# Two graph-convolution layers and a chunked selective state-space scan with residual

A Trainium2 kernel in raw Bass, and a series of changes to it. Each change is traced through the code, then its result is given.

Adjacency blocks stream through a ring of SBUF slots while PE forms the layer products and the vector engine sums rows for the degree scaling. The second part walks slots `g` from `FIRST_SLOT` to `LAST_SLOT`; each of 16 chunks has its stages at fixed offsets from slot 16k, and its sixteen state scans fill slots 16k to 16k + 15. PE writes the small chunk products named in `misc` through the one buffer `misc_ps`, counted by `misc_full` and `misc_free` in the order of the list `misc`. The vector engine scans into rotating `hs` buffers, the activation engine saves the last column and evaluates the functions, Pool multiplies by the C rows, and PE sums the states into `y_ps`. Explicit semaphore waits order all engines and DMAs.

## The inputs

The reference program's inputs, by name, type and shape:

~~~text
x: float32 [8192, 128]
adj: float32 [8192, 8192]
L0_gnn_W: float32 [128, 128]
L0_gnn_b: float32 [128]
L1_gnn_gcn_w: float32 [128, 128]
L1_gnn_gcn_b: float32 [128]
L1_gnn_ln_g: float32 [128]
L1_gnn_ln_b: float32 [128]
L1_gnn_w_in: float32 [128, 512]
L1_gnn_conv_w: float32 [256, 4]
L1_gnn_conv_b: float32 [256]
L1_gnn_w_xp: float32 [256, 40]
L1_gnn_w_dt: float32 [8, 256]
L1_gnn_b_dt: float32 [256]
L1_gnn_A_log: float32 [256, 16]
L1_gnn_D_skip: float32 [256]
L1_gnn_w_out: float32 [256, 128]
~~~

## The kernel

This version passes the check below. Parts that the changes do not touch are left out, as marked.

~~~python
import itertools
from contextlib import ExitStack
import concourse.bass as bass
from concourse import mybir
P = 128
N = 8192
F = 128
DI = 256
DS = 16
RANK = 8
HALVES = DI // P
STRIP = 1024
NS = N // STRIP
TPS = STRIP // P
BJ = 256
JT = BJ // P
NB = N // BJ
BPS = STRIP // BJ
BLOCK = JT * STRIP
MM = 512
RING = 7
RING_A = RING + 1
RING_C = 5
T = 512
NCH = N // T
ARENA = 25 * STRIP + T + 8
CPS = STRIP // T
CT = T // P
NBC = 2 * DS
RANKS = NBC
LOW = 2 * NBC
KP = LOW + NBC
KD = KP + RANK
CONV = 4
LN_EPS = 1e-5
DEG_EPS = 1e-9
HSB = 10
AHEAD = 12
KEPT = 1
DEGREE = 1
GCN, BIAS, STATS, AGGREGATE, NORMALISE = -24, -23, -22, -18, -17
TRANSPOSE, XZ, SILU, DBC, SPLIT = -13, -12, -8, -7, -6
DT, SOFTPLUS, WEIGHTED_U = -5, -4, -3
QSUM, NSUM = (9, 9, 9, 7), 6
LOAD_X1, SKIP, GATE, OUT, RESIDUAL, STORE = 22, 20, 21, 30, 31, 32
PJ = 2 * JT
S1B = 3
CSB = 3
SPARED = 3
F32 = mybir.dt.float32
F32R = mybir.dt.float32r
ALU = mybir.AluOpType
ACT = mybir.ActivationFunctionType
def pass_a_order(i):
    lower, upper = list(range(BPS * i)), list(range(BPS * (i + 1), NB))
    total, products = len(lower) + len(upper), len(lower)
    return [(lower if (n + 1) * products // total > n * products // total else upper).pop(0) for n in range(total)]
def chunk_at(g, stage):
    k, n = divmod(g - stage, DS)
    return k if n == 0 and 0 <= k < NCH else None
def build(nc, adj, x, w0t, b0, gcn_w, gcn_b, ln_g, ln_b, w_in, conv_rows, conv_b, w_x, w_dt, b_dt, a_log, d_skip,
          w_out, ident_in, out):
    x1_dram = nc.dram_tensor("x1_scratch", (P, N // P * F), F32, kind="Internal").ap()
    lower0_dram = nc.dram_tensor("lower0_scratch", (P, N), F32, kind="Internal").ap()
    c_dram = nc.dram_tensor("c_scratch", (NCH, DS * T), F32, kind="Internal").ap()
    upper1_dram = nc.dram_tensor("upper1_scratch", (P, N), F32, kind="Internal").ap()
    loads = [("A", i, s) for i in range(NS) for s in pass_a_order(i)]
    loads += [("B", i, s) for i in reversed(range(NS)) for s in reversed(range(BPS * (i + 1), NB))]
    pairs_of = {k: list(range((k // CPS + 1) * BPS // 2)) for k in range(NCH)}
    for k in (2, 3):
        pairs_of[k] = pairs_of[k][BPS // 2:] + pairs_of[k][:BPS // 2]
    loads += [("C", k, p) for k in (2, 3) for p in pairs_of[k][:BPS // 2]]
    loads += [("C", k, p) for k in (0, 1) for p in pairs_of[k]]
    loads += [("C", k, p) for k in (2, 3) for p in pairs_of[k][BPS // 2:]]
    loads += [("C", k, p) for k in range(4, NCH) for p in pairs_of[k]]
    load_at = {key: q for q, key in enumerate(loads)}
    slot_of, turn_of, last_in_slot = [], [], []
    for phase, _, _ in loads:
        slot = (slot_of[-1] + 1) % {"A": RING_A, "B": RING, "C": RING_C}[phase] if slot_of else 0
        earlier = [q for q, other in enumerate(slot_of) if other == slot]
        last_in_slot.append(earlier[-1] if earlier else None)
        turn_of.append(len(earlier) + 1)
        slot_of.append(slot)
    adds_at, blocks_at = {}, {}
    adds = blocks = 0
    for i in range(NS):
        for n, s in enumerate(pass_a_order(i)):
            adds += n > 0
            adds_at[load_at["A", i, s]] = adds + (n == 0)
            if s < BPS * i:
                blocks += 1
                blocks_at[load_at["A", i, s]] = blocks
        adds += BPS
    adds_per_strip = NB - 1
    assert adds == NS * adds_per_strip
    pieces_at = {}
    pieces = 0
    for q, (phase, i, _) in enumerate(loads):
        if phase == "B" and i < NS - 2:
            pieces += JT
            pieces_at[q] = pieces
        elif phase != "A":
            blocks += 1
            blocks_at[q] = blocks
    FIRST_SLOT, LAST_SLOT = GCN, DS * (NCH - 1) + STORE + 1
    slots = list(range(FIRST_SLOT - 1, LAST_SLOT))
    products = {g: [] for g in slots}
    units = {k: [(k, p, j) for p in pairs_of[k] for j in range(PJ)] for k in range(NCH)}
    ahead = BPS // 2 * PJ
    products[FIRST_SLOT - 1] = units[2][:ahead] + units[3][:ahead] + units[0]
    rest = units[1] + units[2][ahead:] + units[3][ahead:] + [unit for k in range(4, NCH) for unit in units[k]]
    handover = {0: FIRST_SLOT}
    end = DS * (NCH - 1) + GCN - 1
    n, due = 0, 0.0
    for g in range(FIRST_SLOT, end):
        due += (len(rest) - n - due) / (end - g) if g > DBC else n < len(units[1])
        while due >= 1 - 1e-6 and n < len(rest):
            k, p, j = rest[n]
            last = (p, j) == (pairs_of[k][-1], PJ - 1)
            if k > 3 and g < handover.get(k - 2, end) or last and g + 2 < DS * (k - S1B) + GCN + 6:
                break
            products[g].append(rest[n])
            n, due = n + 1, due - 1
            if last:
                handover[k] = g + 2
                assert g + 2 <= DS * k + GCN
    assert n == len(rest)
    block_end = {load_at["C", k, p]: g for g in slots for k, p, _ in products[g]}
    misc = []
    for g in range(FIRST_SLOT, LAST_SLOT):
        for stage, kinds in ((GCN, ["gcn"]), (OUT, ["out"]), (TRANSPOSE, ["tr"]), (XZ, ["xz0"]), (XZ + 1, ["xz1"]),
                             (XZ + 2, ["xz2"]), (XZ + 3, ["xz3"]), (DBC, ["dbc"]), (DT, ["dt0"]),
                             (DT + 1, ["dt1"])):
            k = chunk_at(g, stage)
            if k is not None:
                misc += [(kind, k) for kind in kinds]
    misc_at = {key: m for m, key in enumerate(misc)}
    with ExitStack() as ctx:
        def sb(name, shape, dt=F32):
            return ctx.enter_context(nc.sbuf_tensor(name, shape, dt))
        def sem(name):
            return ctx.enter_context(nc.semaphore(name))
        ring = sb("ring", [P, RING, BLOCK])
        diag_h1 = sb("diag_h1", [P, BPS * BLOCK])
        diag = diag_h1[:, :].rearrange("p (b c) -> p b c", b=BPS)
        h1 = diag_h1[:, 0:N]
        arena_offset = nc.sbuf_base
# ... lines 148 to 153 left out
        def work(cols):
            top[0] += cols
            assert top[0] <= ARENA
            return arena[:, top[0] - cols:top[0]]
# ... lines 158 to 168 left out
        def work2(*dims):
            size = 1
            for d in dims:
                size *= d
            v = work(size)
            if len(dims) == 2:
                v = v.rearrange("p (a b) -> p a b", a=dims[0])
            return v
# ... lines 177 to 218 left out
        ps = ctx.enter_context(nc.psum_tensor("ps", [P, 8, MM], F32))
# ... lines 220 to 295 left out
        NORM_C = 2 * NS
        block = ctx.enter_context(nc.Block())
        def tile_of(h, t):
            return h[:, t * F:(t + 1) * F]
        def rows(v, n):
            return v.rearrange("p (t f) -> p t f", t=n)
        def halves(v):
            return v.rearrange("p (h c) -> p h c", c=MM)
        def piece_of(blk, a):
            return blk.rearrange("p (c a m) -> p a c m", c=CPS, a=JT)[:, a]
        def slot_block(slot):
            return ring[:, slot, :] if slot < RING else eighth
        def misc_of(kind, k):
            return misc_ps
        def evacuated(eng, kind, k):
            eng.wait_ge(misc_free, misc_at[kind, k] + 1)
        QUADS = DS // 4
        QUAD_CHUNKS = NCH - SPARED
        def sums(k, n):
            if k < QUAD_CHUNKS:
                return QUADS * k + n // 4 + 1
            return QUADS * QUAD_CHUNKS + DS // 2 * (k - QUAD_CHUNKS) + n // 2 + 1
        weight_loads = [
            (ident[:, :], ident_in), (w0t_sb[:, :], w0t), (b0_sb[:, :], b0.to_broadcast([P, F])),
            (gw_sb[:, :], gcn_w), (gb_sb[:, :], gcn_b.to_broadcast([P, F])),
            (ln_sb[:, 0:1], ln_g), (ln_sb[:, 1:2], ln_b), (w_in_sb[:, :], w_in),
            (w_conv[:, :, :], conv_rows.to_broadcast([P, CONV * DI]).rearrange("p (k d) -> p k d", k=CONV)), (cols_sb[:, 0, :], conv_b), (cols_sb[:, 1, :], b_dt),
            (cols_sb[:, 2, :], d_skip), (a_sb[:, :, :], a_log), (wo_sb[:, :, :], w_out),
        ]
        weight_loads += [(wx_sb[:, :, r:r + NBC], w_x[:, :, RANK:RANK + NBC]) for r in (0, LOW)]
        for r in (RANKS, RANKS + RANK, KP):
            weight_loads += [(wx_sb[:, :, r:r + RANK], w_x[:, :, 0:RANK]), (wdt_sb[r:r + RANK, :], w_dt)]
        n_weights = len(weight_loads)
        @block.sync
        def _(sp):
            def load(q):
                _, i, s = loads[q]
                old = last_in_slot[q]
                if old is not None:
                    if old in adds_at:
                        sp.wait_ge(adds_done, adds_at[old])
                    if old in blocks_at:
                        sp.wait_ge(blocks_done, blocks_at[old])
                    if old in pieces_at:
                        sp.wait_ge(lo_ready, pieces_at[old])
                    sp.wait_ge(ring_in[slot_of[q]], 16 * (turn_of[q] - 1))
                if loads[q][0] == "C":
                    strip, c = divmod(i, CPS)
                    rows_in = adj[2 * s:2 * s + 2, strip, :, c * JT * T:(c + 1) * JT * T]
                    sp.dma_start(slot_block(slot_of[q]).rearrange("p (s a) -> p s a", s=2),
                                 rows_in.rearrange("s p a -> p s a")).then_inc(ring_in[slot_of[q]], 16)
                else:
                    sp.dma_start(slot_block(slot_of[q]), adj[s, i]).then_inc(ring_in[slot_of[q]], 16)
            for i in range(NS):
                for s in pass_a_order(i):
                    load(load_at["A", i, s])
                for b in range(BPS):
                    if i:
                        sp.wait_ge(adds_done, adds_per_strip * i)
                        sp.wait_ge(diag_done, i)
                        sp.wait_ge(diag_in[b], 16 * i)
                    sp.dma_start(diag[:, b, :], adj[BPS * i + b, i]).then_inc(diag_in[b], 16)
            first_c = load_at["C", 2, pairs_of[2][0]]
            for q in range(load_at["B", NS - 2, NB - 1], first_c):
                load(q)
            q = first_c
            for g in slots:
                pair = (g + 4) // 2
                if g % 2 == 0 and 0 <= pair < NCH * DS // 2:
                    k, n = divmod(2 * pair, DS)
                    if pair == 0:
                        sp.wait_ge(s1_ready, 2)
                    sp.wait_ge(c_out, 16 * (k + 1))
                    if pair >= CSB:
                        sp.wait_ge(mult_done, 2 * (pair - CSB) + 2)
                        sp.wait_ge(c_in[pair % CSB], 16 * (pair // CSB))
                    sp.dma_start(csb[pair % CSB], c_dram[k:k + 1, n * T:(n + 2) * T].rearrange("a (n t) -> a n t", n=2)
                                 .to_broadcast([P, 2, T])).then_inc(c_in[pair % CSB], 16)
                while q < len(loads) and block_end.get(last_in_slot[q], g) <= g:
                    load(q)
                    q += 1
            assert q == len(loads)
        @block.gpsimd
        def _(pool):
            nc.gpsimd.memset(wdt_sb[:, :], 0.0).then_inc(cleared, 1)
            nc.gpsimd.memset(wx_sb[:, :, RANKS:LOW], 0.0).then_inc(cleared, 1)
            nc.gpsimd.memset(ones[:, :], 1.0).then_inc(consts_done, 1)
            nc.gpsimd.memset(minus_half[:, :], -0.5).then_inc(consts_done, 1)
            nc.gpsimd.memset(state[:, :, :], 0.0).then_inc(consts_done, 1)
            pool_steps = itertools.count(1)
            def norm_scale(m, cols):
                pool.wait_ge(base_ready, m + 1)
                if m == 0:
                    pool.wait_ge(consts_done, 3)
                else:
                    pool.wait_ge(norm_ready, m)
                nc.gpsimd.tensor_scalar(nmr[:, 0:cols], mv[:, 0:cols, 0], -1.0, None, ALU.mult)
                nc.gpsimd.tensor_scalar(base[:, 0:cols], mv[:, 0:cols, 1], LN_EPS, None, ALU.add)\
                    .then_inc(pool_step, 1)
                pool.wait_ge(pool_step, next(pool_steps))
                nc.gpsimd.tensor_tensor(rstd[:, 0:cols], base[:, 0:cols], minus_half[:, 0:cols], ALU.pow)\
                    .then_inc(pow_done, 1)
                pool.wait_ge(pow_done, m + 1)
                nc.gpsimd.tensor_tensor(nmr[:, 0:cols], nmr[:, 0:cols], rstd[:, 0:cols], ALU.mult)\
                    .then_inc(norm_ready, 1)
            def degree_scale(m):
                pool.wait_ge(base_ready, m + 1)
                pool.wait_ge(consts_done, 3)
                pool.wait_ge(norm_ready, m)
                nc.gpsimd.tensor_tensor(rstd[:, :], base[:, :], minus_half[:, :], ALU.pow).then_inc(pow_done, 1)
            for i in range(NS):
                norm_scale(2 * i, TPS)
                degree_scale(2 * i + 1)
            for n in range(NS):
                norm_scale(2 * NS + n, TPS)
            for g in range(FIRST_SLOT, LAST_SLOT):
                k = chunk_at(g, AGGREGATE)
                if k is not None:
                    norm_scale(3 * NS + k, CT)
                k = chunk_at(g, WEIGHTED_U)
                if k is not None:
                    if k >= 2:
                        pool.wait_ge(dbu_done, DS * (k - 1))
                    pool.wait_ge(dt_ready, k + 1)
                    pool.wait_ge(u_ready, k + 1)
                    nc.gpsimd.tensor_tensor(w[k % 2], dt[k % 2], u[k % 2], ALU.mult).then_inc(w_ready, 1)
                k = chunk_at(g, GATE)
                if k is not None:
                    pool.wait_ge(y_free, HALVES * (k + 1))
                    pool.wait_ge(sz_ready, k + 1)
                    nc.gpsimd.tensor_tensor(yg, yg, sz[k % 2], ALU.mult).then_inc(yg_ready, 1)
                if 0 <= g < NCH * DS:
                    buf = hs[g % HSB]
                    pool.wait_ge(state_saved, g + 1)
                    pool.wait_ge(c_in[g // 2 % CSB], 16 * (g // (2 * CSB) + 1))
                    c_row = csb[g // 2 % CSB][:, g % 2:g % 2 + 1, :].to_broadcast([P, HALVES, T])
                    nc.gpsimd.tensor_tensor(buf, buf, c_row, ALU.mult).then_inc(mult_done, 1)
                    k, n = divmod(g, DS)
                    if k < QUAD_CHUNKS and n % 4 == 2 and n >= 6:
                        q = g // 4 - 1
                        pool.wait_ge(quad_in, 16 * (q - k + 1))
# ... lines 437 to 451 left out
        def _(dve):
            steps = [0]
            def step(ins):
                steps[0] += 1
                ins.then_inc(dve_step, 1)
                dve.wait_ge(dve_step, steps[0])
            powers = [0]
            def tile_stats(tiles, first=0):
                for t, v in enumerate(tiles, first):
                    ins = nc.vector.bn_stats(stats[:, t, :], v)
                return ins
            def norm_stats(tiles, taken=0):
                n = len(tiles)
                step(tile_stats(tiles[taken:], taken))
                aggregate(n)
            def aggregate(n):
                if powers[0]:
                    dve.wait_ge(norm_ready, powers[0])
                for t in range(n):
                    ins = nc.vector.bn_aggr(mv[:, t, :], stats[:, t, :])
                ins.then_inc(base_ready, 1)
                powers[0] += 1
            def constants():
# ... lines 475 to 480 left out
                nc.vector.tensor_tensor(l1_stage[ranks, 0:DI], wdt_sb[ranks, :], wdt_parts[ranks, :].bitcast(F32),
                                        ALU.subtract).then_inc(wdt_low, 1)
                nc.vector.tensor_tensor(w_conv[:, :, :], w_conv[:, :, :],
                                        w_in_sb[:, 0:DI].unsqueeze(1).to_broadcast([P, CONV, DI]), ALU.mult)\
# ... lines 485 to 487 left out
            def degree_base(i):
                dve.wait_ge(fold_done, i + 1)
                dve.wait_ge(normed, i + 1)
                powers[0] += 1
                nc.vector.tensor_scalar(base[:, :], ps_deg, DEG_EPS, None, ALU.add).then_inc(base_ready, 1)
            def scale_h0(i):
                dve.wait_ge(pow_done, powers[0])
                deg = dcol[:, i * TPS:(i + 1) * TPS]
                nc.vector.tensor_copy(deg, rstd[:, :]).then_inc(norm_ready, 1)
                dve.wait_ge(norm_ready, powers[0])
                hv = rows(h0[:, i * STRIP:(i + 1) * STRIP], TPS)
                nc.vector.tensor_tensor(hv, hv, deg.unsqueeze(2).to_broadcast([P, TPS, F]),
                                        ALU.mult).then_inc(h0_ready, 1)
            total_adds = 0
            for i in range(NS):
                order = [("ring", load_at["A", i, s]) for s in pass_a_order(i)] + [("diag", b) for b in range(BPS)]
                def arrived(where):
                    kind, q = where
                    if kind == "ring":
                        dve.wait_ge(ring_in[slot_of[q]], 16 * turn_of[q])
                        return slot_block(slot_of[q])
                    dve.wait_ge(diag_in[q], 16 * (i + 1))
                    return diag[:, q, :]
# ... lines 511 to 516 left out
                for n, where in enumerate(order[2:]):
# ... lines 518 to 521 left out
                    if n == 4:
                        if i == 1:
                            constants()
                        if i == 2:
                            dve.wait_ge(wdt_placed, 16)
                            nc.vector.tensor_copy(wdt_parts[:, :], wdt_sb[0:KD, :]).then_inc(wdt_ready, 1)
                        dve.wait_ge(xs_in[i % 2], 16 * (i // 2 + 1))
                        if i:
# ... lines 530 to 539 left out
            def low_part(r, q, a):
# ... lines 541 to 550 left out
                nc.vector.tensor_tensor(halves(adj_parts[:, buf, 1, :]), piece_of(slot_block(slot_of[q]), a),
                                        halves(adj_parts[:, buf, 0, :].bitcast(F32)), ALU.subtract).then_inc(lo_ready, 1)
            def complete(n, stage):
                i = NS - 1 - n
                if stage == 0 and n:
# ... lines 556 to 596 left out
            for g in range(FIRST_SLOT, LAST_SLOT):
                for k in range(NCH):
                    if handover[k] != g:
                        continue
                    dve.wait_ge(blocks_done, blocks_at[load_at["C", k, pairs_of[k][-1]]])
                    sums_in = acc_c[k % 2] if k >= 2 else y_ps[:, k, :]
                    if k < CPS:
# ... lines 604 to 606 left out
                    elif k < CPS * (NS - 1):
                        dve.wait_ge(l1_back[k % S1B], 16 * ((k - CPS) // S1B + 1))
                        nc.vector.tensor_tensor(s1[k % S1B], sums_in, s1[k % S1B], ALU.add).then_inc(s1_ready, 1)
                    else:
                        dve.wait_ge(misc_full, misc_at["gcn", k - S1B] + 1)
                        nc.vector.tensor_copy(s1[k % S1B], sums_in).then_inc(s1_ready, 1)
                if 0 <= g < NCH * DS:
                    k, n = divmod(g, DS)
                    if n == 0:
                        dve.wait_ge(w_ready, k + 1)
                    dve.wait_ge(b_ready, g + 1)
                    if g:
# ... lines 619 to 623 left out
                if k is not None:
                    dve.wait_ge(misc_full, misc_at["gcn", k] + 1)
                    if k:
                        dve.wait_ge(misc_full, misc_at["tr", k - 1] + 1)
                    nc.vector.tensor_tensor(gbuf, rows(misc_of("gcn", k), CT),
                                            gb_sb[:, :].unsqueeze(1).to_broadcast([P, CT, F]), ALU.add)\
                        .then_inc(misc_free, 1)
                for t in range(CT):
                    k = chunk_at(g, STATS + t)
                    if k is not None:
                        if t == 0:
                            dve.wait_ge(normed, NORM_C + k)
                            dve.wait_ge(relu_done, k + 1)
                        ins = nc.vector.bn_stats(stats[:, t, :], gbuf[:, t, :])
                        if t == CT - 1:
                            ins.then_inc(stats_done, 1)
                k = chunk_at(g, AGGREGATE)
                if k is not None:
                    dve.wait_ge(stats_done, k + 1)
                    aggregate(CT)
                k = chunk_at(g, SPLIT)
                if k is not None:
                    dve.wait_ge(bc_high, k + 1)
                    low = parts[k % 2][LOW:KD, :]
                    nc.vector.tensor_tensor(low, misc_of("dbc", k)[LOW:KD, :], low.bitcast(F32), ALU.subtract)\
                        .then_inc(misc_free, 1)
                for h in range(HALVES):
                    k = chunk_at(g, SKIP + h)
                    if k is None:
                        continue
                    if h == 0:
                        dve.wait_ge(nsum_done, sums(k, DS - 1))
                        if k:
                            dve.wait_ge(misc_full, misc_at["out", k - 1] + 1)
                    nc.vector.scalar_tensor_tensor(yg[:, h, :], u[k % 2][:, h, :], cols_sb[:, 2, h:h + 1],
                                                   y_ps[:, h, :], ALU.mult, ALU.add).then_inc(y_free, 1)
                k = chunk_at(g, RESIDUAL)
                if k is not None:
                    dve.wait_ge(misc_full, misc_at["out", k] + 1)
                    dve.wait_ge(x1t_in, 16 * (k + 1))
                    nc.vector.tensor_tensor(x1t, rows(misc_of("out", k), CT), x1t, ALU.add)\
                        .then_inc(misc_free, 1)
                if 0 <= g < NCH * DS:
                    k, n = divmod(g, DS)
                    dve.wait_ge(da_ready, g + 1)
                    if k:
                        dve.wait_ge(state_saved, g - DS + 1)
                    if g >= HSB:
                        k_old, n_old = divmod(g - HSB, DS)
                        if k_old < QUAD_CHUNKS and n_old % 4:
                            dve.wait_ge(quad_done, (g - HSB) // 4 + 1)
                        else:
                            dve.wait_ge(nsum_done, sums(k_old, n_old))
                    dve.wait_ge(dbu_done, g + 1)
                    for h in range(HALVES):
                        nc.vector.tensor_tensor_scan(hs[g % HSB][:, h, :], da[g % 3][:, h, :], dbu_ps[g % 2][:, h, :],
                                                     state[:, h, n:n + 1], ALU.mult, ALU.add).then_inc(scan_done, 1)
        @block.tensor
        def _(pe):
            def arrived(q):
                pe.wait_ge(ring_in[slot_of[q]], 16 * turn_of[q])
                return slot_block(slot_of[q])
            def product(acc, h, s, blk, start, stop):
                for a in range(JT):
                    for c in range(STRIP // MM):
                        last = nc.tensor.matmul(acc[:, c, :], tile_of(h, JT * s + a),
                                                blk[:, (c * JT + a) * MM:(c * JT + a + 1) * MM],
                                                start=start and a == 0, stop=stop and a == JT - 1)
                return last
            pe.wait_ge(consts_done, 3)
            def diagonal(i):
                pe.wait_ge(h0_ready, i + 1)
                for b in range(BPS):
                    pe.wait_ge(diag_in[b], 16 * (i + 1))
                    last = product(acc0[i % 2], h0, BPS * i + b, diag[:, b, :], i == 0 and b == 0, b == BPS - 1)
                last.then_inc(diag_done, 1)
            def fold(i):
                pe.wait_ge(rows_summed, i + 1)
                if i:
                    pe.wait_ge(h0_ready, i)
                for t in range(TPS):
                    col = t // CT * JT * MM + t % CT * P
                    last = nc.tensor.matmul(ps_deg[:, t:t + 1], rowacc[i % 2][:, col:col + P], ones[:, :],
                                            start=True, stop=True)
                last.then_inc(fold_done, 1)
            for i in range(NS):
# ... lines 710 to 713 left out
                for n, s in enumerate(lower):
                    if n == min(AHEAD, len(lower) - BPS):
                        diagonal(i - 1)
                    if n == len(lower) - kept:
                        fold(i)
                    pe.wait_ge(h0_ready, s // BPS + 1)
                    product(acc0[i % 2], h0, s, arrived(load_at["A", i, s]), n == 0, False)\
                        .then_inc(blocks_done, 1)
# ... lines 722 to 724 left out
            def through_w(n, i):
                if n == 0:
                    pe.wait_ge(part_ready, NS)
                    src = l0_sums[i % 2]
                else:
                    pe.wait_ge(s0_ready, n)
                    pe.wait_ge(x1_ready, n)
                    src = s0
                for t in range(TPS):
                    last = nc.tensor.matmul(ps_w[:, t // CT, t % CT * F:(t % CT + 1) * F],
                                            src[:, t * P:(t + 1) * P], w0t_sb[:, :], start=True, stop=True)
                last.then_inc(w_done, 1)
# ... lines 737 to 748 left out
            def split_product(acc, r, a, layer, start, stop):
                buf, blk = r % 2, r // JT
                for adj_part, h_part in ((0, 0), (0, 1), (1, 0)):
                    if adj_part:
                        pe.wait_ge(lo_ready, r + 1)
                    for c in range(STRIP // MM):
                        last = nc.tensor.matmul(
                            acc[:, c, :], h_parts[:, blk % 2, layer, h_part, a * F:(a + 1) * F],
                            adj_parts[:, buf, adj_part, c * MM:(c + 1) * MM],
                            start=start and (adj_part, h_part) == (0, 0), stop=stop and adj_part == 1)
                return last
# ... lines 760 to 793 left out
            def use_misc(key):
                if misc_at[key]:
                    pe.wait_ge(misc_free, misc_at[key])
                return misc_ps
            c_products(products[FIRST_SLOT - 1])
            for g in range(FIRST_SLOT, LAST_SLOT):
# ... lines 800 to 807 left out
                for n in range(QUADS):
                    k = chunk_at(g, 4 * n + QSUM[n])
                    if k is not None and k < QUAD_CHUNKS:
                        pe.wait_ge(quad_done, QUADS * k + n + 1)
                        if n == 0 and k:
                            pe.wait_ge(y_free, HALVES * k)
# ... lines 814 to 830 left out
                if k is not None:
# ... lines 832 to 836 left out
                    last.then_inc(misc_full, 1)
                k = chunk_at(g, OUT)
                if k is not None:
                    pe.wait_ge(yg_ready, k + 1)
                    m_ps = use_misc(("out", k))
                    for t in range(CT):
                        for h in range(HALVES):
                            last = nc.tensor.matmul(m_ps[:, t * F:(t + 1) * F], yg[:, h, t * P:(t + 1) * P],
                                                    wo_sb[:, h, :], start=h == 0, stop=h == HALVES - 1)
                    last.then_inc(misc_full, 1)
                k = chunk_at(g, TRANSPOSE)
                if k is not None:
                    pe.wait_ge(normed, NORM_C + k + 1)
                    m_ps = use_misc(("tr", k))
                    for t in range(CT):
                        last = nc.tensor.transpose(m_ps[:, t * P:(t + 1) * P], gbuf[:, t, :], ident[:, :])
                    last.then_inc(misc_full, 1)
                for c in range(2 * HALVES):
                    k = chunk_at(g, XZ + c)
                    if k is not None:
                        evacuated(pe, "tr", k)
                        m_ps = use_misc((f"xz{c}", k))
                        if c < HALVES:
                            pe.wait_ge(halo_done, k + 1)
                            pe.wait_ge(w_conv_ready, 1)
                            for tap in range(CONV):
                                last = nc.tensor.matmul(m_ps, w_conv[:, tap, c * P:(c + 1) * P],
                                                        h_t[:, 1 + tap:1 + tap + T],
                                                        start=tap == 0, stop=tap == CONV - 1)
                        else:
                            last = nc.tensor.matmul(m_ps, w_in_sb[:, c * P:(c + 1) * P], h_t[:, CONV:CONV + T],
                                                    start=True, stop=True)
                        last.then_inc(misc_full, 1)
                k = chunk_at(g, DBC)
                if k is not None:
                    pe.wait_ge(u_ready, k + 1)
                    m_ps = use_misc(("dbc", k))
                    for h in range(HALVES):
# ... lines 875 to 888 left out
        def _(act):
            def load_xs(n, i):
                act.dma_start(xs[n % 2], x[:, i * STRIP:(i + 1) * STRIP]).then_inc(xs_in[n % 2], 16)
# ... lines 892 to 896 left out
            def normalise(src, dst, n, func):
                for t in range(n):
                    last = nc.scalar.activation(dst[t], src[t], func, bias=nmr[:, t:t + 1], scale=rstd[:, t:t + 1])
                last.then_inc(normed, 1)
            act.wait_ge(weights_in, 16 * n_weights)
            nc.scalar.activation(a_sb[:, :, :], a_sb[:, :, :], ACT.Exp).then_inc(a_done, 1)
            def move_part(i):
                act.wait_ge(diag_done, i + 1)
                if i >= 2:
                    act.wait_ge(l0_out[i % 2], 16 * (i // 2))
                nc.scalar.activation(halves(l0_sums[i % 2]), acc0[i % 2], ACT.Copy).then_inc(part_ready, 1)
                if i < NS - 1:
                    act.wait_ge(part_ready, i + 1)
                    act.dma_start(lower0_dram[:, i * STRIP:(i + 1) * STRIP], l0_sums[i % 2])\
                        .then_inc(l0_out[i % 2], 16)
# ... lines 912 to 925 left out
            def load_l0(n):
                i = NS - 1 - n
                act.dma_start(l0_sums[i % 2], lower0_dram[:, i * STRIP:(i + 1) * STRIP]).then_inc(l0_back[i % 2], 16)
# ... lines 929 to 931 left out
            def high_part(r, q, a):
# ... lines 933 to 935 left out
                if a == 0:
                    s = loads[q][2]
                    for layer, h in enumerate((h0, h1)):
                        if layer:
                            act.wait_ge(normed, NS + NS - s // BPS)
                        nc.scalar.activation(h_parts[:, blk % 2, layer, 0, :], h[:, JT * s * F:JT * (s + 1) * F],
                                             ACT.Copy).then_inc(h_hi_ready, 1)
# ... lines 943 to 945 left out
            def layer1_input(n):
                i = NS - 1 - n
                act.wait_ge(norm_ready, 2 * NS + n + 1)
                if n == 0:
                    act.wait_ge(diag_done, NS)
                normalise([tile_of(x1[n % 2], t) for t in range(TPS)],
                          [tile_of(h1, i * TPS + t) for t in range(TPS)], TPS, ACT.Relu)
                act.dma_start(x1_dram[:, i * STRIP:(i + 1) * STRIP], x1[n % 2]).then_inc(x1_out[n % 2], 16)
                m = n + 2
                if m < NS:
                    load_xs(m, NS - 1 - m)
                    if n:
                        act.wait_ge(s0_ready, n)
                    else:
                        act.wait_ge(w_done, 1)
                    load_l0(m)
            def move_layer1(n, i):
                q = load_at["B", i, BPS * (i + 1)]
                if n:
                    act.wait_ge(pieces_done, pieces_at[q])
                else:
                    act.wait_ge(blocks_done, blocks_at[q])
                if n:
                    act.wait_ge(l1_out, 16 * n)
                nc.scalar.activation(halves(l1_stage), acc1, ACT.Copy).then_inc(l1_staged, 1)
                act.wait_ge(l1_staged, n + 1)
                act.dma_start(upper1_dram[:, i * STRIP:(i + 1) * STRIP], l1_stage).then_inc(l1_out, 16)
            layer1_input(0)
            r = 0
            for n, i in enumerate(reversed(range(NS - 2)), 1):
                strip_pieces = [(load_at["B", i, s], a) for s in reversed(range(BPS * (i + 1), NB)) for a in range(JT)]
                for m, (q, a) in enumerate(strip_pieces):
                    high_part(r, q, a)
                    r += 1
                    if m == (1 if n == 1 else 0):
                        move_layer1(n - 1, i + 1)
                    if m == 7:
                        layer1_input(n)
            move_layer1(NS - 2, 0)
            layer1_input(NS - 1)
            act.wait_ge(w_done, NS)
            act.wait_ge(normed, NORM_C)
            def evacuate(key, dst, **more):
                act.wait_ge(misc_full, misc_at[key] + 1)
                src = misc_of(*key)[0:dst.shape[0], :]
                nc.scalar.activation(dst, src, ACT.Identity if more else ACT.Copy, **more)\
                    .then_inc(misc_free, 1)
            for g in range(FIRST_SLOT, LAST_SLOT):
                if 1 <= g <= NCH * DS:
                    act.wait_ge(scan_done, 2 * g)
                    n = (g - 1) % DS
                    nc.scalar.activation(state[:, :, n:n + 1], hs[(g - 1) % HSB][:, :, T - 1:T], ACT.Copy)\
                        .then_inc(state_saved, 1)
                if 0 <= g + 2 < NCH * DS:
                    k, n = divmod(g + 2, DS)
                    if n == 0:
                        act.wait_ge(dt_ready, k + 1)
                    for h in range(HALVES):
                        last = nc.scalar.activation(da[(g + 2) % 3][:, h, :], dt[k % 2][:, h, :], ACT.Exp,
                                                    scale=a_sb[:, h, n:n + 1])
                    last.then_inc(da_ready, 1)
                if g == TRANSPOSE:
                    for b in range(2):
                        act.wait_ge(x1_out[b], 16 * NS // 2)
                    act.wait_ge(l1_out, 16 * (NS - 1))
                for k in range(CPS, CPS * (NS - 1)):
                    if max(handover[k] - 4, TRANSPOSE) == g:
                        if k >= S1B:
                            act.wait_ge(misc_full, misc_at["gcn", k - S1B] + 1)
                        act.dma_start(s1[k % S1B], upper1_dram[:, k * T:(k + 1) * T]).then_inc(l1_back[k % S1B], 16)
                k = chunk_at(g, LOAD_X1)
                if k is not None:
                    act.wait_ge(out_done, 16 * k)
                    act.dma_start(x1t, rows(x1_dram[:, k * T:(k + 1) * T], CT)).then_inc(x1t_in, 16)
                k = chunk_at(g, BIAS)
                if k is not None:
                    evacuated(act, "gcn", k)
                    nc.scalar.activation(gbuf, gbuf, ACT.Relu).then_inc(relu_done, 1)
                k = chunk_at(g, TRANSPOSE)
                if k is not None:
                    if k:
                        evacuated(act, "tr", k - 1)
                        nc.scalar.activation(h_t[:, 1:CONV], h_t[:, T + 1:T + CONV], ACT.Copy).then_inc(halo_done, 1)
                        act.wait_ge(halo_done, k + 1)
                    else:
                        nc.scalar.activation(h_t[:, 1:CONV], ident[:, 0:CONV - 1], ACT.Copy, scale=0.0)\
                            .then_inc(halo_done, 1)
                    evacuate(("tr", k), h_t[:, CONV:CONV + T], scale=ln_sb[:, 0:1], bias=ln_sb[:, 1:2])
                for c in range(2 * HALVES):
                    k = chunk_at(g, XZ + c)
                    if k is None:
                        continue
                    if c < HALVES:
                        evacuate((f"xz{c}", k), cv[:, c, :], bias=cols_sb[:, 0, c:c + 1], scale=1.0)
                    else:
                        if k >= 2:
                            act.wait_ge(yg_ready, k - 1)
                        evacuate((f"xz{c}", k), sz[k % 2][:, c - HALVES, :])
                k = chunk_at(g, SILU)
                if k is not None:
                    evacuated(act, "xz1", k)
                    nc.scalar.activation(u[k % 2], cv, ACT.Silu).then_inc(u_ready, 1)
                    evacuated(act, "xz3", k)
                    nc.scalar.activation(sz[k % 2], sz[k % 2], ACT.Silu).then_inc(sz_ready, 1)
                k = chunk_at(g, DBC)
                if k is not None:
                    act.wait_ge(misc_full, misc_at["dbc", k] + 1)
                    if k:
                        evacuated(act, "dbc", k - 1)
                        act.wait_ge(c_out, 16 * k)
                    nc.scalar.activation(parts[k % 2][:, :], misc_of("dbc", k)[0:KD, :], ACT.Copy).then_inc(bc_high, 1)
                    nc.scalar.activation(bcv[0:2 * DS, :], misc_of("dbc", k)[0:2 * DS, :], ACT.Copy)\
                        .then_inc(c_copied, 1)
                    act.wait_ge(c_copied, k + 1)
                    act.dma_start(c_dram[k:k + 1, :].rearrange("a (n t) -> (a n) t", n=DS), bcv[DS:2 * DS, :])\
                        .then_inc(c_out, 16)
                for h in range(HALVES):
                    k = chunk_at(g, DT + h)
                    if k is not None:
                        if k >= 2 and h == 0:
                            act.wait_ge(w_ready, k - 1)
                        evacuate((f"dt{h}", k), dt[k % 2][:, h, :], bias=cols_sb[:, 1, h:h + 1], scale=1.0)
                k = chunk_at(g, SOFTPLUS)
                if k is not None:
                    evacuated(act, "dt1", k)
                    nc.scalar.activation(dt[k % 2], dt[k % 2], ACT.Softplus).then_inc(dt_ready, 1)
                k = chunk_at(g, NORMALISE)
                if k is not None:
# ... lines 1074 to 1077 left out
                if k is not None:
                    evacuated(act, "out", k)
                    act.dma_start(rows(out[:, k * T:(k + 1) * T], CT), x1t).then_inc(out_done, 16)
            act.wait_ge(out_done, 16 * NCH)
def kernel(x, adj, L0_gnn_W, L0_gnn_b, L1_gnn_gcn_w, L1_gnn_gcn_b, L1_gnn_ln_g, L1_gnn_ln_b, L1_gnn_w_in,
           L1_gnn_conv_w, L1_gnn_conv_b, L1_gnn_w_xp, L1_gnn_w_dt, L1_gnn_b_dt, L1_gnn_A_log, L1_gnn_D_skip,
# ... lines 1084 to 1087 left out
    def by_halves(a):
        a = np.asarray(a)
        return a.reshape(HALVES, P, -1).transpose(1, 0, 2)
    def column(a):
        return np.asarray(a).reshape(P, 1)
# ... lines 1093 to 1114 left out
    for name, a in laid_out.items():
        arrays[name] = np.ascontiguousarray(a)
        args[name] = nc.dram_tensor(name, arrays[name].shape, F32, kind="ExternalInput").ap()
    out = nc.dram_tensor("out", (P, N), F32, kind="ExternalOutput").ap()
# ... lines 1119 to 1122 left out
~~~

## The check

Each version is built for the chip and then run in the instruction-level simulator with its race detector on. The run must end, and the outputs must be finite and agree with the reference within bounds. A version can fail by a data race (a PSUM bank conflict among them), a semaphore race, a deadlock, NaN or inf, wrong values, a read of memory that it has not written, or a refusal by the build. The simulator fills memory that was never written with NaN and refuses most reads of bytes that still belong to an earlier tile.

## Change 1, to the kernel above

~~~diff
--- before.py
+++ after.py
@@ -20,7 +20,7 @@
 MM = 512
 RING = 7
 RING_A = RING + 1
-RING_C = 5
+RING_C = 4
 T = 512
 NCH = N // T
 ARENA = 25 * STRIP + T + 8
@@ -34,15 +34,15 @@
 CONV = 4
 LN_EPS = 1e-5
 DEG_EPS = 1e-9
-HSB = 10
+HSB = 12
 AHEAD = 12
 KEPT = 1
 DEGREE = 1
-GCN, BIAS, STATS, AGGREGATE, NORMALISE = -24, -23, -22, -18, -17
-TRANSPOSE, XZ, SILU, DBC, SPLIT = -13, -12, -8, -7, -6
+GCN, BIAS, STATS, AGGREGATE, NORMALISE = -26, -25, -23, -19, -18
+TRANSPOSE, XZ, SILU, DBC, SPLIT = -14, (-13, -11, -9, -8), -8, -7, -6
 DT, SOFTPLUS, WEIGHTED_U = -5, -4, -3
-QSUM, NSUM = (9, 9, 9, 7), 6
-LOAD_X1, SKIP, GATE, OUT, RESIDUAL, STORE = 22, 20, 21, 30, 31, 32
+QSUM, NSUM = (11, 11, 10, 8), 6
+LOAD_X1, SKIP, GATE, OUT, RESIDUAL, STORE = 22, 21, 22, 30, 32, 33
 PJ = 2 * JT
 S1B = 3
 CSB = 3
@@ -69,9 +69,9 @@
     pairs_of = {k: list(range((k // CPS + 1) * BPS // 2)) for k in range(NCH)}
     for k in (2, 3):
         pairs_of[k] = pairs_of[k][BPS // 2:] + pairs_of[k][:BPS // 2]
-    loads += [("C", k, p) for k in (2, 3) for p in pairs_of[k][:BPS // 2]]
+    loads += [("C", k, p) for k, n in ((2, BPS // 2), (3, 1)) for p in pairs_of[k][:n]]
     loads += [("C", k, p) for k in (0, 1) for p in pairs_of[k]]
-    loads += [("C", k, p) for k in (2, 3) for p in pairs_of[k][BPS // 2:]]
+    loads += [("C", k, p) for k, n in ((2, BPS // 2), (3, 1)) for p in pairs_of[k][n:]]
     loads += [("C", k, p) for k in range(4, NCH) for p in pairs_of[k]]
     load_at = {key: q for q, key in enumerate(loads)}
     slot_of, turn_of, last_in_slot = [], [], []
@@ -107,29 +107,29 @@
     products = {g: [] for g in slots}
     units = {k: [(k, p, j) for p in pairs_of[k] for j in range(PJ)] for k in range(NCH)}
     ahead = BPS // 2 * PJ
-    products[FIRST_SLOT - 1] = units[2][:ahead] + units[3][:ahead] + units[0]
-    rest = units[1] + units[2][ahead:] + units[3][ahead:] + [unit for k in range(4, NCH) for unit in units[k]]
+    products[FIRST_SLOT - 1] = units[2][:ahead] + units[3][:PJ] + units[0]
+    rest = units[1] + units[2][ahead:] + units[3][PJ:] + [unit for k in range(4, NCH) for unit in units[k]]
     handover = {0: FIRST_SLOT}
-    end = DS * (NCH - 1) + GCN - 1
+    end = DS * (NCH - 1) + GCN - 2
     n, due = 0, 0.0
     for g in range(FIRST_SLOT, end):
         due += (len(rest) - n - due) / (end - g) if g > DBC else n < len(units[1])
         while due >= 1 - 1e-6 and n < len(rest):
             k, p, j = rest[n]
             last = (p, j) == (pairs_of[k][-1], PJ - 1)
-            if k > 3 and g < handover.get(k - 2, end) or last and g + 2 < DS * (k - S1B) + GCN + 6:
+            if k > 3 and g < handover.get(k - 2, end) or last and g + 3 < DS * (k - S1B) + GCN + 6:
                 break
             products[g].append(rest[n])
             n, due = n + 1, due - 1
             if last:
-                handover[k] = g + 2
-                assert g + 2 <= DS * k + GCN
+                handover[k] = g + 3
+                assert g + 3 <= DS * k + GCN
     assert n == len(rest)
     block_end = {load_at["C", k, p]: g for g in slots for k, p, _ in products[g]}
     misc = []
     for g in range(FIRST_SLOT, LAST_SLOT):
-        for stage, kinds in ((GCN, ["gcn"]), (OUT, ["out"]), (TRANSPOSE, ["tr"]), (XZ, ["xz0"]), (XZ + 1, ["xz1"]),
-                             (XZ + 2, ["xz2"]), (XZ + 3, ["xz3"]), (DBC, ["dbc"]), (DT, ["dt0"]),
+        for stage, kinds in ((GCN, ["gcn"]), (OUT, ["out"]), (TRANSPOSE, ["tr"]), (XZ[0], ["xz0"]), (XZ[1], ["xz1"]),
+                             (XZ[2], ["xz2"]), (XZ[3], ["xz3"]), (DBC, ["dbc"]), (DT, ["dt0"]),
                              (DT + 1, ["dt1"])):
             k = chunk_at(g, stage)
             if k is not None:
@@ -413,7 +413,7 @@
                 if k is not None:
                     norm_scale(3 * NS + k, CT)
                 k = chunk_at(g, WEIGHTED_U)
-                if k is not None:
+                if k:
                     if k >= 2:
                         pool.wait_ge(dbu_done, DS * (k - 1))
                     pool.wait_ge(dt_ready, k + 1)
@@ -852,7 +852,7 @@
                         last = nc.tensor.transpose(m_ps[:, t * P:(t + 1) * P], gbuf[:, t, :], ident[:, :])
                     last.then_inc(misc_full, 1)
                 for c in range(2 * HALVES):
-                    k = chunk_at(g, XZ + c)
+                    k = chunk_at(g, XZ[c])
                     if k is not None:
                         evacuated(pe, "tr", k)
                         m_ps = use_misc((f"xz{c}", k))
@@ -979,7 +979,7 @@
                     r += 1
                     if m == (1 if n == 1 else 0):
                         move_layer1(n - 1, i + 1)
-                    if m == 7:
+                    if m == (7 if n == 1 else 9):
                         layer1_input(n)
             move_layer1(NS - 2, 0)
             layer1_input(NS - 1)
@@ -990,6 +990,9 @@
                 src = misc_of(*key)[0:dst.shape[0], :]
                 nc.scalar.activation(dst, src, ACT.Identity if more else ACT.Copy, **more)\
                     .then_inc(misc_free, 1)
+            def silu_u(k):
+                evacuated(act, "xz1", k)
+                nc.scalar.activation(u[k % 2], cv, ACT.Silu).then_inc(u_ready, 1)
             for g in range(FIRST_SLOT, LAST_SLOT):
                 if 1 <= g <= NCH * DS:
                     act.wait_ge(scan_done, 2 * g)
@@ -1032,19 +1035,21 @@
                             .then_inc(halo_done, 1)
                     evacuate(("tr", k), h_t[:, CONV:CONV + T], scale=ln_sb[:, 0:1], bias=ln_sb[:, 1:2])
                 for c in range(2 * HALVES):
-                    k = chunk_at(g, XZ + c)
+                    k = chunk_at(g, XZ[c])
                     if k is None:
                         continue
                     if c < HALVES:
                         evacuate((f"xz{c}", k), cv[:, c, :], bias=cols_sb[:, 0, c:c + 1], scale=1.0)
+                        if (c, k) == (1, 0):
+                            silu_u(0)
                     else:
                         if k >= 2:
                             act.wait_ge(yg_ready, k - 1)
                         evacuate((f"xz{c}", k), sz[k % 2][:, c - HALVES, :])
                 k = chunk_at(g, SILU)
                 if k is not None:
-                    evacuated(act, "xz1", k)
-                    nc.scalar.activation(u[k % 2], cv, ACT.Silu).then_inc(u_ready, 1)
+                    if k:
+                        silu_u(k)
                     evacuated(act, "xz3", k)
                     nc.scalar.activation(sz[k % 2], sz[k % 2], ACT.Silu).then_inc(sz_ready, 1)
                 k = chunk_at(g, DBC)
~~~

The change retimes the chunk stages, gives `XZ` per-product offsets, sets `RING_C` to 4 and `HSB` to 12, runs chunk 0's `silu_u` after its second `cv` half, and makes Pool's `WEIGHTED_U` branch conditional on `if k:`. Two things are to be checked: whether each `hs` buffer's readers have finished before a scan rewrites it, and whether `w[0]` is written and `w_ready` reaches `k + 1` for every chunk.

A scan in slot `g` writes `hs[g % HSB]`, so with twelve buffers the first rewrite falls in slot 12. There the vector engine waits on `nsum_done` for a quad's first member and on `quad_done` for the other three. PE's quad sums stand at most 11 slots after that first member. The buffers are guarded, but slot 12 is never reached.

Pool's branch is now `if k:`. In slot -3 `chunk_at(g, WEIGHTED_U)` is 0, which is false, so Pool skips chunk 0's write of `w[0]` and its increment. Pool's next `w_ready` increment is chunk 1's, in slot 13.

In slot 0 the vector engine waits at `dve.wait_ge(w_ready, k + 1)`, 1 against 0, ahead of its two scans. The activation engine in slot 1 waits at `act.wait_ge(scan_done, 2 * g)`, 2 against 0, before it raises `state_saved`. Pool in slot 0 waits at `pool.wait_ge(state_saved, g + 1)`, 1 against 0, and its slot 13 lies behind that wait. Pool needs the activation engine, which needs the scans, which need Pool: the circle is closed.

Verdict: it deadlocks.

Result: the version deadlocked.

~~~text
DeadlockException: Deadlock detected!
simulate(): machine quiescent with 26 timeline(s) still parked — deadlock:
  core 0 I-13188: parked on DeviceAcquire { device: Engine { engine: PE, component: WAIT_STAGE }, role: OTHER, parts: DeviceParts { mask: 65535, mode: 0 } }
  core 0 I-13188: parked on SemWait { wait: SyncWait { sync_type: semaphore, id: 174, ant_name: Some("scan_done"), wait_mode: sem_ge_imm, wait_value: Some(2), wait_reg: None }, receive_overhead_ns: 29 }
  core 0 I-13189: parked on DeviceAcquire { device: Engine { engine: PE, component: WAIT_STAGE }, role: OTHER, parts: DeviceParts { mask: 65535, mode: 0 } }
  core 0 I-13190: parked on DeviceAcquire { device: Engine { engine: PE, component: WAIT_STAGE }, role: OTHER, parts: DeviceParts { mask: 65535, mode: 0 } }
[cut]
~~~

## Change 2, to the kernel above

~~~diff
--- before.py
+++ after.py
@@ -20,7 +20,7 @@
 MM = 512
 RING = 7
 RING_A = RING + 1
-RING_C = 5
+RING_C = 4
 T = 512
 NCH = N // T
 ARENA = 25 * STRIP + T + 8
@@ -34,15 +34,15 @@
 CONV = 4
 LN_EPS = 1e-5
 DEG_EPS = 1e-9
-HSB = 10
+HSB = 12
 AHEAD = 12
 KEPT = 1
 DEGREE = 1
-GCN, BIAS, STATS, AGGREGATE, NORMALISE = -24, -23, -22, -18, -17
-TRANSPOSE, XZ, SILU, DBC, SPLIT = -13, -12, -8, -7, -6
+GCN, BIAS, STATS, AGGREGATE, NORMALISE = -26, -25, -23, -19, -18
+TRANSPOSE, XZ, SILU, DBC, SPLIT = -14, (-13, -11, -9, -8), -8, -7, -6
 DT, SOFTPLUS, WEIGHTED_U = -5, -4, -3
-QSUM, NSUM = (9, 9, 9, 7), 6
-LOAD_X1, SKIP, GATE, OUT, RESIDUAL, STORE = 22, 20, 21, 30, 31, 32
+QSUM, NSUM = (11, 11, 10, 8), 6
+LOAD_X1, SKIP, GATE, OUT, RESIDUAL, STORE = 22, 21, 22, 30, 32, 33
 PJ = 2 * JT
 S1B = 3
 CSB = 3
@@ -69,9 +69,9 @@
     pairs_of = {k: list(range((k // CPS + 1) * BPS // 2)) for k in range(NCH)}
     for k in (2, 3):
         pairs_of[k] = pairs_of[k][BPS // 2:] + pairs_of[k][:BPS // 2]
-    loads += [("C", k, p) for k in (2, 3) for p in pairs_of[k][:BPS // 2]]
+    loads += [("C", k, p) for k, n in ((2, BPS // 2), (3, 1)) for p in pairs_of[k][:n]]
     loads += [("C", k, p) for k in (0, 1) for p in pairs_of[k]]
-    loads += [("C", k, p) for k in (2, 3) for p in pairs_of[k][BPS // 2:]]
+    loads += [("C", k, p) for k, n in ((2, BPS // 2), (3, 1)) for p in pairs_of[k][n:]]
     loads += [("C", k, p) for k in range(4, NCH) for p in pairs_of[k]]
     load_at = {key: q for q, key in enumerate(loads)}
     slot_of, turn_of, last_in_slot = [], [], []
@@ -107,29 +107,29 @@
     products = {g: [] for g in slots}
     units = {k: [(k, p, j) for p in pairs_of[k] for j in range(PJ)] for k in range(NCH)}
     ahead = BPS // 2 * PJ
-    products[FIRST_SLOT - 1] = units[2][:ahead] + units[3][:ahead] + units[0]
-    rest = units[1] + units[2][ahead:] + units[3][ahead:] + [unit for k in range(4, NCH) for unit in units[k]]
+    products[FIRST_SLOT - 1] = units[2][:ahead] + units[3][:PJ] + units[0]
+    rest = units[1] + units[2][ahead:] + units[3][PJ:] + [unit for k in range(4, NCH) for unit in units[k]]
     handover = {0: FIRST_SLOT}
-    end = DS * (NCH - 1) + GCN - 1
+    end = DS * (NCH - 1) + GCN - 2
     n, due = 0, 0.0
     for g in range(FIRST_SLOT, end):
         due += (len(rest) - n - due) / (end - g) if g > DBC else n < len(units[1])
         while due >= 1 - 1e-6 and n < len(rest):
             k, p, j = rest[n]
             last = (p, j) == (pairs_of[k][-1], PJ - 1)
-            if k > 3 and g < handover.get(k - 2, end) or last and g + 2 < DS * (k - S1B) + GCN + 6:
+            if k > 3 and g < handover.get(k - 2, end) or last and g + 3 < DS * (k - S1B) + GCN + 6:
                 break
             products[g].append(rest[n])
             n, due = n + 1, due - 1
             if last:
-                handover[k] = g + 2
-                assert g + 2 <= DS * k + GCN
+                handover[k] = g + 3
+                assert g + 3 <= DS * k + GCN
     assert n == len(rest)
     block_end = {load_at["C", k, p]: g for g in slots for k, p, _ in products[g]}
     misc = []
     for g in range(FIRST_SLOT, LAST_SLOT):
-        for stage, kinds in ((GCN, ["gcn"]), (OUT, ["out"]), (TRANSPOSE, ["tr"]), (XZ, ["xz0"]), (XZ + 1, ["xz1"]),
-                             (XZ + 2, ["xz2"]), (XZ + 3, ["xz3"]), (DBC, ["dbc"]), (DT, ["dt0"]),
+        for stage, kinds in ((GCN, ["gcn"]), (OUT, ["out"]), (TRANSPOSE, ["tr"]), (XZ[0], ["xz0"]), (XZ[1], ["xz1"]),
+                             (XZ[2], ["xz2"]), (XZ[3], ["xz3"]), (DBC, ["dbc"]), (DT, ["dt0"]),
                              (DT + 1, ["dt1"])):
             k = chunk_at(g, stage)
             if k is not None:
@@ -852,7 +852,7 @@
                         last = nc.tensor.transpose(m_ps[:, t * P:(t + 1) * P], gbuf[:, t, :], ident[:, :])
                     last.then_inc(misc_full, 1)
                 for c in range(2 * HALVES):
-                    k = chunk_at(g, XZ + c)
+                    k = chunk_at(g, XZ[c])
                     if k is not None:
                         evacuated(pe, "tr", k)
                         m_ps = use_misc((f"xz{c}", k))
@@ -979,7 +979,7 @@
                     r += 1
                     if m == (1 if n == 1 else 0):
                         move_layer1(n - 1, i + 1)
-                    if m == 7:
+                    if m == (7 if n == 1 else 9):
                         layer1_input(n)
             move_layer1(NS - 2, 0)
             layer1_input(NS - 1)
@@ -990,6 +990,9 @@
                 src = misc_of(*key)[0:dst.shape[0], :]
                 nc.scalar.activation(dst, src, ACT.Identity if more else ACT.Copy, **more)\
                     .then_inc(misc_free, 1)
+            def silu_u(k):
+                evacuated(act, "xz1", k)
+                nc.scalar.activation(u[k % 2], cv, ACT.Silu).then_inc(u_ready, 1)
             for g in range(FIRST_SLOT, LAST_SLOT):
                 if 1 <= g <= NCH * DS:
                     act.wait_ge(scan_done, 2 * g)
@@ -1032,19 +1035,21 @@
                             .then_inc(halo_done, 1)
                     evacuate(("tr", k), h_t[:, CONV:CONV + T], scale=ln_sb[:, 0:1], bias=ln_sb[:, 1:2])
                 for c in range(2 * HALVES):
-                    k = chunk_at(g, XZ + c)
+                    k = chunk_at(g, XZ[c])
                     if k is None:
                         continue
                     if c < HALVES:
                         evacuate((f"xz{c}", k), cv[:, c, :], bias=cols_sb[:, 0, c:c + 1], scale=1.0)
+                        if (c, k) == (1, 0):
+                            silu_u(0)
                     else:
                         if k >= 2:
                             act.wait_ge(yg_ready, k - 1)
                         evacuate((f"xz{c}", k), sz[k % 2][:, c - HALVES, :])
                 k = chunk_at(g, SILU)
                 if k is not None:
-                    evacuated(act, "xz1", k)
-                    nc.scalar.activation(u[k % 2], cv, ACT.Silu).then_inc(u_ready, 1)
+                    if k:
+                        silu_u(k)
                     evacuated(act, "xz3", k)
                     nc.scalar.activation(sz[k % 2], sz[k % 2], ACT.Silu).then_inc(sz_ready, 1)
                 k = chunk_at(g, DBC)
~~~

The change retimes the chunk stages, gives `XZ` per-product offsets, sets `RING_C` to 4 and `HSB` to 12, moves handovers to `g + 3`, and runs chunk 0's `silu_u` after its second `cv` half. Two things are to be checked: whether each of the twelve `hs` buffers is free when a scan rewrites it, and whether `misc_full` and `misc_free` counts follow the order of `misc` under the new offsets.

The scan in slot `g` rewrites the buffer of slot g - 12, say 16k + 4n + r. For chunks below 13 and r from 1 to 3, the vector engine waits for `quad_done` of 4k + n + 1, the count PE itself awaits before that quad's sum. For r = 0 it waits for `nsum_done` of 4k + n + 1. PE sums the quad 11, 11, 10 or 8 slots after its first scan, always before slot 12 of the rewrite. For every buffer that one of the last three chunks filled, it waits for `nsum_done`.

`misc_of` always returns `misc_ps`. `use_misc` holds entry m until `misc_free` is m, and its first reader waits for `misc_full` of m + 1, so one entry is open at a time. Modulo 16 the products take slots 2, 3, 5, 6, 7, 8, 9, 11, 12 and 14, all different. `SPLIT` frees `dbc` in slot 10, before `dt0` in 11; `RESIDUAL` frees `out` in slot 0, before `tr` in 2. Chunk 0's `silu_u` follows the activation engine's own release of `xz1` and still raises `u_ready` once. The handover assertion holds too: the last unit stands in slot 211, and chunk 15 hands over in 214 against a limit of 214.

Verdict: it passes the check.

Result: the version passed the check.

## Change 3, on top of change 2

~~~diff
--- before.py
+++ after.py
@@ -413,7 +413,7 @@
                 if k is not None:
                     norm_scale(3 * NS + k, CT)
                 k = chunk_at(g, WEIGHTED_U)
-                if k is not None:
+                if k:
                     if k >= 2:
                         pool.wait_ge(dbu_done, DS * (k - 1))
                     pool.wait_ge(dt_ready, k + 1)
@@ -641,12 +641,6 @@
                 if k is not None:
                     dve.wait_ge(stats_done, k + 1)
                     aggregate(CT)
-                k = chunk_at(g, SPLIT)
-                if k is not None:
-                    dve.wait_ge(bc_high, k + 1)
-                    low = parts[k % 2][LOW:KD, :]
-                    nc.vector.tensor_tensor(low, misc_of("dbc", k)[LOW:KD, :], low.bitcast(F32), ALU.subtract)\
-                        .then_inc(misc_free, 1)
                 for h in range(HALVES):
                     k = chunk_at(g, SKIP + h)
                     if k is None:
@@ -678,6 +672,15 @@
                     for h in range(HALVES):
                         nc.vector.tensor_tensor_scan(hs[g % HSB][:, h, :], da[g % 3][:, h, :], dbu_ps[g % 2][:, h, :],
                                                      state[:, h, n:n + 1], ALU.mult, ALU.add).then_inc(scan_done, 1)
+                k = chunk_at(g, SPLIT)
+                if k is not None:
+                    dve.wait_ge(bc_high, k + 1)
+                    low = parts[k % 2][LOW:KD, :]
+                    nc.vector.tensor_tensor(low, misc_of("dbc", k)[LOW:KD, :], low.bitcast(F32), ALU.subtract)\
+                        .then_inc(misc_free, 1)
+                if chunk_at(g, WEIGHTED_U) == 0:
+                    dve.wait_ge(dt_ready, 1)
+                    nc.vector.tensor_tensor(w[0], dt[0], u[0], ALU.mult).then_inc(w_ready, 1)
         @block.tensor
         def _(pe):
             def arrived(q):
@@ -1040,16 +1043,14 @@
                         continue
                     if c < HALVES:
                         evacuate((f"xz{c}", k), cv[:, c, :], bias=cols_sb[:, 0, c:c + 1], scale=1.0)
-                        if (c, k) == (1, 0):
-                            silu_u(0)
                     else:
                         if k >= 2:
                             act.wait_ge(yg_ready, k - 1)
                         evacuate((f"xz{c}", k), sz[k % 2][:, c - HALVES, :])
                 k = chunk_at(g, SILU)
                 if k is not None:
-                    if k:
-                        silu_u(k)
+                    evacuated(act, "xz1", k)
+                    nc.scalar.activation(u[k % 2], cv, ACT.Silu).then_inc(u_ready, 1)
                     evacuated(act, "xz3", k)
                     nc.scalar.activation(sz[k % 2], sz[k % 2], ACT.Silu).then_inc(sz_ready, 1)
                 k = chunk_at(g, DBC)
~~~

The change moves chunk 0's `w[0]` product from Pool to the vector engine, places it and `SPLIT` after the slot's scans, and returns chunk 0's `u` activation to the `SILU` stage. Two things are to be checked: whether `w_ready`, now incremented by two engines, reaches `k + 1` only once chunk `k`'s `w` is written, and whether `u[0]` is complete before the `DBC` product and `w[0]` read it.

Chunk 0's increment of `w_ready` comes from the vector engine in slot -3; Pool, under `if k:`, adds one for each chunk from 1 on, in slot 16k - 3. Pool's slot 13 lies behind `pool.wait_ge(state_saved, g + 1)` of its slot 0. That needs `scan_done` of 2, and the slot 0 scans follow `dve.wait_ge(w_ready, k + 1)` on the vector engine. Count 1 is therefore `w[0]`, and count k + 1 includes chunk k's product. `SPLIT`, after the scans of slot 16k - 6, still precedes `dt0` in slot 16k - 5.

`u[0]` is written in slot -8 and raises `u_ready` to 1; PE's `DBC` product in slot -7 waits for that count. The vector engine's product waits only for `dt_ready` of 1. Softplus raises it after `evacuated(act, "dt1", k)`. In `misc`, `dt1` follows `dbc`, and `use_misc` admits an entry only after all earlier ones are released. The `dbc` product itself waited for `u_ready`, so `dt_ready` of 1 implies that both `dt[0]` and `u[0]` are complete.

Verdict: it passes the check.

Result: the version passed the check.

## Change 4, on top of change 2

~~~diff
--- before.py
+++ after.py
@@ -47,6 +47,7 @@
 S1B = 3
 CSB = 3
 SPARED = 3
+SLOT_US = 4.2
 F32 = mybir.dt.float32
 F32R = mybir.dt.float32r
 ALU = mybir.AluOpType
@@ -109,11 +110,22 @@
     ahead = BPS // 2 * PJ
     products[FIRST_SLOT - 1] = units[2][:ahead] + units[3][:PJ] + units[0]
     rest = units[1] + units[2][ahead:] + units[3][PJ:] + [unit for k in range(4, NCH) for unit in units[k]]
+    QUADS = DS // 4
+    def small_us(g):
+        us = 0.25
+        for stage, cost in ((GCN, 1.2), (TRANSPOSE, 0.5), (XZ[0], 3.7), (XZ[1], 3.7), (XZ[2], 1.1), (XZ[3], 1.1),
+                            (DBC, 2.0), (DT, 0.3), (DT + 1, 0.3), (OUT, 2.3)):
+            us += cost if chunk_at(g, stage) is not None else 0
+        return us + 1.75 * sum(chunk_at(g, DS // QUADS * n + QSUM[n]) is not None for n in range(QUADS))
     handover = {0: FIRST_SLOT}
     end = DS * (NCH - 1) + GCN - 2
     n, due = 0, 0.0
     for g in range(FIRST_SLOT, end):
-        due += (len(rest) - n - due) / (end - g) if g > DBC else n < len(units[1])
+        if g > DBC:
+            room = sum(max(SLOT_US - small_us(h), 0) for h in range(g, end))
+            due += (len(rest) - n - due) * max(SLOT_US - small_us(g), 0) / room
+        else:
+            due += n < len(units[1])
         while due >= 1 - 1e-6 and n < len(rest):
             k, p, j = rest[n]
             last = (p, j) == (pairs_of[k][-1], PJ - 1)
@@ -309,7 +321,6 @@
             return misc_ps
         def evacuated(eng, kind, k):
             eng.wait_ge(misc_free, misc_at[kind, k] + 1)
-        QUADS = DS // 4
         QUAD_CHUNKS = NCH - SPARED
         def sums(k, n):
             if k < QUAD_CHUNKS:
@@ -413,7 +424,7 @@
                 if k is not None:
                     norm_scale(3 * NS + k, CT)
                 k = chunk_at(g, WEIGHTED_U)
-                if k is not None:
+                if k:
                     if k >= 2:
                         pool.wait_ge(dbu_done, DS * (k - 1))
                     pool.wait_ge(dt_ready, k + 1)
@@ -641,12 +652,6 @@
                 if k is not None:
                     dve.wait_ge(stats_done, k + 1)
                     aggregate(CT)
-                k = chunk_at(g, SPLIT)
-                if k is not None:
-                    dve.wait_ge(bc_high, k + 1)
-                    low = parts[k % 2][LOW:KD, :]
-                    nc.vector.tensor_tensor(low, misc_of("dbc", k)[LOW:KD, :], low.bitcast(F32), ALU.subtract)\
-                        .then_inc(misc_free, 1)
                 for h in range(HALVES):
                     k = chunk_at(g, SKIP + h)
                     if k is None:
@@ -678,6 +683,15 @@
                     for h in range(HALVES):
                         nc.vector.tensor_tensor_scan(hs[g % HSB][:, h, :], da[g % 3][:, h, :], dbu_ps[g % 2][:, h, :],
                                                      state[:, h, n:n + 1], ALU.mult, ALU.add).then_inc(scan_done, 1)
+                k = chunk_at(g, SPLIT)
+                if k is not None:
+                    dve.wait_ge(bc_high, k + 1)
+                    low = parts[k % 2][LOW:KD, :]
+                    nc.vector.tensor_tensor(low, misc_of("dbc", k)[LOW:KD, :], low.bitcast(F32), ALU.subtract)\
+                        .then_inc(misc_free, 1)
+                if chunk_at(g, WEIGHTED_U) == 0:
+                    dve.wait_ge(dt_ready, 1)
+                    nc.vector.tensor_tensor(w[0], dt[0], u[0], ALU.mult).then_inc(w_ready, 1)
         @block.tensor
         def _(pe):
             def arrived(q):
~~~

The change spreads `products` over slots by the room `small_us` leaves under `SLOT_US`, moves chunk 0's `w[0]` product from Pool to the vector engine, and places it and `SPLIT` after the slot's scans. Two things are to be checked: whether the new spread places all of `rest` and meets every `handover` assertion, and whether `w_ready` and `misc_free` are incremented in time for every waiting engine.

The eight `units[1]` go one to a slot from -26, so `handover[1]` is -16 against a limit of -10. That leaves 548 units for slots -6 to 211. The room is 40.0 in a full period of 16 slots and 558.75 over the span, a pace of 0.98 unit per unit of room. Chunk 2 hands over in slot -1 against 6, and chunks 3 to 13 keep 20 slots or more. Chunks 14 and 15 end in slots 186 and 211, handing over in 189 and 214 against 198 and 214. Slot 211 has room 0.25, so the division is defined and the last unit is placed.

Chunk 0's `w_ready` increment follows `dt_ready` of 1 in the vector engine's slot -3, ahead of its own wait in slot 0. Pool's first increment, in slot 13, lies behind `state_saved` of 1, which needs the slot 0 scans, so count k + 1 includes chunk k. `dt_ready` follows `dt1`, hence `dbc`, whose product waited for `u_ready`. `SPLIT` releases `misc_free` in slot 16k - 6, one slot before `dt0`.

Verdict: it passes the check.

Result: the version passed the check.

## Change 5, on top of change 2

~~~diff
--- before.py
+++ after.py
@@ -117,13 +117,13 @@
         while due >= 1 - 1e-6 and n < len(rest):
             k, p, j = rest[n]
             last = (p, j) == (pairs_of[k][-1], PJ - 1)
-            if k > 3 and g < handover.get(k - 2, end) or last and g + 3 < DS * (k - S1B) + GCN + 6:
+            if k > 3 and g < handover.get(k - 2, end) or last and g + 2 < DS * (k - S1B) + GCN + 6:
                 break
             products[g].append(rest[n])
             n, due = n + 1, due - 1
             if last:
-                handover[k] = g + 3
-                assert g + 3 <= DS * k + GCN
+                handover[k] = g + 2
+                assert g + 2 <= DS * k + GCN
     assert n == len(rest)
     block_end = {load_at["C", k, p]: g for g in slots for k, p, _ in products[g]}
     misc = []
@@ -413,7 +413,7 @@
                 if k is not None:
                     norm_scale(3 * NS + k, CT)
                 k = chunk_at(g, WEIGHTED_U)
-                if k is not None:
+                if k:
                     if k >= 2:
                         pool.wait_ge(dbu_done, DS * (k - 1))
                     pool.wait_ge(dt_ready, k + 1)
@@ -641,12 +641,6 @@
                 if k is not None:
                     dve.wait_ge(stats_done, k + 1)
                     aggregate(CT)
-                k = chunk_at(g, SPLIT)
-                if k is not None:
-                    dve.wait_ge(bc_high, k + 1)
-                    low = parts[k % 2][LOW:KD, :]
-                    nc.vector.tensor_tensor(low, misc_of("dbc", k)[LOW:KD, :], low.bitcast(F32), ALU.subtract)\
-                        .then_inc(misc_free, 1)
                 for h in range(HALVES):
                     k = chunk_at(g, SKIP + h)
                     if k is None:
@@ -678,6 +672,15 @@
                     for h in range(HALVES):
                         nc.vector.tensor_tensor_scan(hs[g % HSB][:, h, :], da[g % 3][:, h, :], dbu_ps[g % 2][:, h, :],
                                                      state[:, h, n:n + 1], ALU.mult, ALU.add).then_inc(scan_done, 1)
+                k = chunk_at(g, SPLIT)
+                if k is not None:
+                    dve.wait_ge(bc_high, k + 1)
+                    low = parts[k % 2][LOW:KD, :]
+                    nc.vector.tensor_tensor(low, misc_of("dbc", k)[LOW:KD, :], low.bitcast(F32), ALU.subtract)\
+                        .then_inc(misc_free, 1)
+                if chunk_at(g, WEIGHTED_U) == 0:
+                    dve.wait_ge(dt_ready, 1)
+                    nc.vector.tensor_tensor(w[0], dt[0], u[0], ALU.mult).then_inc(w_ready, 1)
         @block.tensor
         def _(pe):
             def arrived(q):
~~~

The change shortens the handover distance from `g + 3` to `g + 2`, moves chunk 0's `w[0]` product from Pool to the vector engine, and places it and `SPLIT` after the slot's scans. Two things are to be checked: whether each handover still finds its sums complete and its `s1` buffer free without a circular wait, and whether `w[0]` is written from finished `dt[0]` and `u[0]` before `w_ready` admits its readers.

From chunk 1 on, PE's last unit of chunk k stands in slot `g` and the vector engine's handover in slot g + 2, where it first waits for that block's `blocks_done` count. The sums are complete by that wait, and PE's slot is the earlier one. At 548 units over slots -6 to 211, chunks 14 and 15 end in 186 and 211 and hand over in 188 and 213, within 198 and 214. The break keeps `handover[k]` at or above `DS * (k - S1B) + GCN + 6`. The reload of `s1[k % S1B]` starts at most four slots sooner, so at least two slots after the `gcn` product of chunk k - 3, whose `misc_full` count it awaits. Chunks 14 and 15 await that count on the vector engine.

`dt_ready` reaches 1 after Softplus, which waits for the release of `dt1`. That entry follows `dbc` in `misc`, and the `dbc` product waited for `u_ready`, so `dt[0]` and `u[0]` are finished. The vector engine alone supplies the first `w_ready` count: Pool's slot 13 needs `state_saved` of 1, hence the slot 0 scans, which stand behind `w_ready` of 1.

Verdict: it passes the check.

Result: the version passed the check.
